# A change to a kernel

A Trainium2 kernel in raw Bass. Each change is traced through the code before it is run; then its result is given, and at the end why.

## The inputs

From the reference program:

~~~python
kernel_name = 'mk_cond_resid_d1_seqx_r4_586c96'
~~~

The reference program's inputs, by name, type and shape:

~~~text
x: float32 [128, 64, 1024]
cond_512: float32 [128, 128]
L0_cond_weights: float32 [4, 64, 64, 3]
L0_cond_biases: float32 [4, 64]
L0_cond_mod_w: float32 [4, 64, 128]
L0_cond_mod_b: float32 [4, 64]
~~~

## The kernel

This version passes the check below. Parts that the changes do not touch are left out, as marked.

~~~python
from contextlib import ExitStack
import concourse.bass as bass
from concourse import mybir
ALU = mybir.AluOpType
ACT = mybir.ActivationFunctionType
F32 = mybir.dt.float32
F32R = mybir.dt.float32r
B = 128
C = 64
NG = 8
NGR = B // NG
Q = 4
NQ = B // Q
EC = 32
K = 513
XR = 3
TR = 2
EPS = 1e-8 * (C * 9)
STAGE_A = [[(0, 0)], [(0, 1), (1, 0)], [(1, 1)]]
STAGE_B = [[0, 1], [0, 1, 2], [0, 1, 2], [2]]
PIECE_SLOT = [0, 0, 1, 2, 3, 4, 5]
def build(nc, xin, xe, l0, a2, b1, q3, ed, wt, mwt, bb, st, out):
    with ExitStack() as ctx:
        def sb(name, shape, dt=F32):
            return ctx.enter_context(nc.sbuf_tensor(name, shape, dt))
        def sem(name):
            return ctx.enter_context(nc.semaphore(name))
        X = sb("X", [128, XR, Q, K])
        T = sb("T", [128, TR, Q, K])
        xh = sb("xh", [128, 2, K + 1], F32R)
        xl = sb("xl", [128, 2, K + 1], F32R)
        zh = sb("zh", [128, 2, 516], F32R)
        zl = sb("zl", [128, 2, 516], F32R)
        Wh = sb("Wh", [128, 2, 4, NG, 2, C], F32R)
        Wl = sb("Wl", [128, 2, 4, NG, 2, C], F32R)
        GT = sb("GT", [128, 4, NG * C])
# ... lines 37 to 39 left out
        Q3f = sb("Q3f", [128, 2, NG * C])
        Q3h = sb("Q3h", [128, 2, NG * C], F32R)
        Q3l = sb("Q3l", [128, 1, NG * C], F32R)
        L0h = sb("L0h", [128, 256], F32R)
        L0l = sb("L0l", [128, 256], F32R)
        A2h = sb("A2h", [128, 512], F32R)
        A2l = sb("A2l", [128, 512], F32R)
        B1h = sb("B1h", [128, 6, 2, C], F32R)
# ... lines 48 to 51 left out
        E = sb("E", [128, 4, 3, 128])
        MW = sb("MW", [128, 4, 128])
        ST = sb("ST", [128, B])
        BB = sb("BB", [128, 2, 4])
        S = sb("S", [128, 4, B])
        AA = sb("AA", [128, 4, B])
        DD = sb("DD", [128, 4, B])
        tmp = sb("tmp", [128, 4, B])
        WSQ = sb("WSQ", [64, 4, 128])
        WSM = sb("WSM", [64, 2, 128])
# ... lines 62 to 64 left out
        D32 = sb("D32", [128, B])
        b0z = sb("b0z", [128, B])
        hb = sb("hb", [128, B])
        cv = sb("cv", [128, B])
        XE = sb("XE", [128, B, 7])
        XS = sb("XS", [128, EC, 7])
        ZE = sb("ZE", [128, EC, 6])
        Y = sb("Y", [128, EC, 10])
        Y1 = sb("Y1", [128, EC, 9])
        Y2 = sb("Y2", [128, EC, 8])
        U = sb("U", [128, EC, 8])
        HH = sb("HH", [128, EC, 8])
        XB = sb("XB", [128, EC, 5])
        EP = sb("EP", [128, B, 2])
        WT = T[0:64, 0].rearrange("p q k -> p (q k)")[:, 0:1536].rearrange("p (l t m) -> p l t m", l=4, t=3)
        SQ = T[0:64, 1].rearrange("p q k -> p (q k)")[:, 0:1536].rearrange("p (l t m) -> p l t m", l=4, t=3)
        b1s = GT[:, 0:3, :].rearrange("p v n -> p (v n)")[:, 0:14 * C].rearrange("p (s i) -> p s i", i=C)
        b1p = Q2f[:, :, :].rearrange("p v n -> p (v n)")
        RR = MW[:, :, :]
        b1w = GT[:, 0:3, :].rearrange("p v n -> p (v n)")
        L0f = GT[:, :, :].rearrange("p v n -> p (v n)")[:, 14 * C:18 * C]
        A2f = GT[:, :, :].rearrange("p v n -> p (v n)")[:, 18 * C:26 * C]
        def psum(name):
            return ctx.enter_context(nc.psum_tensor(name, [128, 512], F32))
        pz = [psum("pz0"), psum("pz1")]
        po = [psum("po0"), psum("po1")]
        pc = [psum("pc0"), psum("pc1")]
        pe_ = psum("pe")
        ps = psum("ps")
        s_in = {n: sem("i_" + n) for n in ("mwt", "st", "bb", "wt", "q3", "a2", "l0", "b1", "ed", "xe")}
        s_x = [sem(f"x{i}") for i in range(XR)]
        s_st = [sem(f"st{i}") for i in range(TR)]
        s_wx, s_wc = sem("wx"), sem("wc")
        s_xh, s_xl, s_zh, s_zl = sem("xh"), sem("xl"), sem("zh"), sem("zl")
        s_z, s_o, s_t = sem("z"), sem("o"), sem("t")
        s_fin = sem("fin")
        s_c, s_ce = sem("c"), sem("ce")
        s_q3f, s_q3h, s_q3l = sem("q3f"), sem("q3h"), sem("q3l")
        s_q2h, s_q2l, s_wh, s_wl = sem("q2h"), sem("q2l"), sem("wh"), sem("wl")
        s_e, s_ed = sem("e"), sem("ed")
        s_pp, s_ch = sem("pp"), sem("ch")
        s_ms = sem("ms")
        s_sq = sem("sq")
        s_sc, s_wh0 = sem("sc"), sem("wh0")
        s_b1 = sem("b1")
        SC_SQ2, SC_A2, SC_SQ, SC_WL, SC_A, SC_B1D, SC_D, SC_HB1, SC_HB2, SC_CV = range(1, 11)
        r32 = lambda ap: ap.bitcast(F32)
        def bc(ap, n):
            return ap.unsqueeze(2).to_broadcast([ap.shape[0], ap.shape[1], n])
        def split_mm(eng, o, wh_, wl_, rh, rl, first, last):
            eng.matmul(o, wh_, rh, start=first, stop=False)
            eng.matmul(o, wh_, rl, start=False, stop=False)
            return eng.matmul(o, wl_, rh, start=False, stop=last)
        def lone_mm(eng, o, wh_, wl_, r, first, last):
            eng.matmul(o, wh_, r, start=first, stop=False)
            return eng.matmul(o, wl_, r, start=False, stop=last)
        def lone_low(eng, h, f):
            return eng.tensor_tensor(h, f, r32(h), ALU.subtract)
# ... lines 123 to 132 left out
        def _(sp):
            for n, dst, src in (("mwt", MW[:], mwt.rearrange("p (l m) -> p l m", l=4)),
                                ("bb", BB[:], bb.rearrange("p (k l) -> p k l", k=2)),
                                ("b1", b1w[:, 0:14 * C], b1),
                                ("q3", q3s[:], q3.rearrange("p (k o) -> p k o", k=2))):
                sp.dma_start(dst, src).then_inc(s_in[n], 16)
            def load(n):
                if n >= XR:
                    sp.wait_ge(s_fin, n - XR + 1)
                sp.dma_start(X[:, n % XR], xin[n * Q:(n + 1) * Q].rearrange("b p k -> p b k")
                             ).then_inc(s_x[n % XR], 16)
            def store(n):
                if n < NQ - 1:
                    sp.wait_ge(s_fin, n + 1)
                    sp.dma_start(out[n * Q:(n + 1) * Q].rearrange("b p k -> p b k"), T[:, n % TR]
                                 ).then_inc(s_st[n % TR], 16)
                    return
                for j in range(Q):
                    sp.wait_ge(s_fin, n + 1 + j)
                    sp.dma_start(out[n * Q + j], T[:, n % TR, j, :]).then_inc(s_st[n % TR], 16)
            load(0)
            sp.dma_start(XE[:], xe).then_inc(s_in["xe"], 16)
            for n in range(1, XR):
                load(n)
            for n in range(NQ):
                store(n)
                if n + XR < NQ:
                    load(n + XR)
            for i in range(TR):
                sp.wait_ge(s_st[i], 16 * (len(range(i, NQ, TR)) + (Q - 1 if (NQ - 1) % TR == i else 0)))
        @block.tensor
        def _(pe):
            def conv_z(b):
                pe.wait_ge(s_xh, b + 1)
                pe.wait_ge(s_xl, b + 1)
                if b >= 2:
                    pe.wait_ge(s_zh, b - 1)
                    pe.wait_ge(s_zl, b - 1)
                for j in range(2):
                    m = split_mm(pe, pz[b % 2][:, :], L0h[:, 128 * j:128 * j + 128], L0l[:, 128 * j:128 * j + 128],
                                 xh[:, b % 2, j:j + 512], xl[:, b % 2, j:j + 512], j == 0, j == 1)
                m.then_inc(s_z, 1)
            def conv_o(b):
                g, i = divmod(b, NG)
                if i == 0:
                    pe.wait_ge(s_wh, 4 * (g + 1))
                    pe.wait_ge(s_wl, 4 * (g + 1))
                    pe.wait_ge(s_wx, 4 * (g + 1))
                    pe.wait_ge(s_wc, 4 * (g + 1))
                pe.wait_ge(s_zh, b + 1)
                pe.wait_ge(s_zl, b + 1)
                if b >= 2:
                    pe.wait_ge(s_t, b - 1)
                for j in range(4):
                    w = [t[:, g % 2, j, i].rearrange("p r o -> p (r o)") for t in (Wh, Wl)]
                    m = split_mm(pe, po[b % 2][:, :], w[0], w[1], zh[:, b % 2, j:j + 512], zl[:, b % 2, j:j + 512],
                                 j == 0, j == 3)
                m.then_inc(s_o, 1)
            def piece(g, k):
                n = 7 * g + k
                o = pc[n % 2][:, :]
                if n >= 2:
                    pe.wait_ge(s_ce, n - 1)
                if k == 0:
                    pe.wait_ge(s_q3h, g + 1)
                    pe.wait_ge(s_q3l, 2 * g + 2)
                if k < 3:
                    prods = STAGE_A[k]
                    for x, (p, d) in enumerate(prods):
                        c0 = 128 * d + 256 * p
                        w = A2h[:, c0:c0 + 128], A2l[:, c0:c0 + 128]
                        if p == 0:
                            m = split_mm(pe, o, *w, Q3h[:, 0, :], Q3l[:, 0, :], x == 0, x == len(prods) - 1)
                        else:
                            m = lone_mm(pe, o, *w, Q3h[:, 1, :], x == 0, x == len(prods) - 1)
                else:
                    v = k - 3
                    need = 3 * g + STAGE_B[v][-1] + 1
                    pe.wait_ge(s_q2h, need)
                    pe.wait_ge(s_q2l, need)
                    for x, p in enumerate(STAGE_B[v]):
                        first, last = x == 0, x == len(STAGE_B[v]) - 1
                        if p < 2:
                            w = [t[:, 2 * v - p + 1].rearrange("p r i -> p (r i)") for t in (B1h, B1l)]
                            m = split_mm(pe, o, *w, Q2h[:, p, :], Q2l[:, p, :], first, last)
                        else:
                            w = [t[:, v - 1].rearrange("p r i -> p (r i)") for t in (B1dh, B1dl)]
                            m = lone_mm(pe, o, *w, Q2h[:, 2, :], first, last)
                m.then_inc(s_c, 1)
            def edge(c, k):
                pe.wait_ge(s_ed, 5 * c + k + 1)
                if k == 0:
                    for t in range(3):
                        m = pe.matmul(pe_[:, 0:5 * EC], E[:, 0, t, :], XS[:, :, t:t + 5], start=t == 0, stop=t == 2)
                elif k == 1:
                    pe.matmul(pe_[:, 0:5 * EC], E[:, 1, 0, :], ZE[:, :, 1:6], start=True, stop=False)
                    pe.matmul(pe_[:, 0:5 * EC], E[:, 1, 2, :], ZE[:, :, 0:5], start=False, stop=True)
                    m = pe.matmul(pe_[:, 5 * EC:9 * EC], E[:, 1, 1, :], ZE[:, :, 1:5], start=True, stop=True)
                elif k == 2:
                    for t in range(3):
                        m = pe.matmul(pe_[:, 0:6 * EC], E[:, 2, t, :], U[:, :, t:t + 6], start=t == 0, stop=t == 2)
                else:
                    for t in range(3):
                        m = pe.matmul(pe_[:, 0:2 * EC], E[:, 3, t, :], XB[:, :, t:t + 3:2], start=t == 0, stop=t == 2)
                m.then_inc(s_e, 1)
            for n in ("mwt", "st"):
                pe.wait_ge(s_in[n], 16)
            for l in range(4):
                m = pe.matmul(ps[:, l * 128:l * 128 + 128], MW[:, l, :], ST[:, :], start=True, stop=True)
            m.then_inc(s_pp, 1)
            pe.wait_ge(s_sc, SC_SQ2)
            pe.matmul(ps[:, 256:384], WSQ[:, 2, :], tmp[0:64, 2, :], start=True, stop=True).then_inc(s_pp, 1)
            pe.wait_ge(s_sc, SC_SQ)
            for l in (0, 1, 3):
                m = pe.matmul(ps[:, l * 128:l * 128 + 128], WSQ[:, l, :], tmp[0:64, l, :], start=True, stop=True)
            m.then_inc(s_pp, 1)
            pe.wait_ge(s_sc, SC_WL)
            piece(0, 0)
            piece(0, 1)
            conv_z(0)
            piece(0, 2)
            pe.wait_ge(s_b1, 7)
            pe.wait_ge(s_sc, SC_B1D)
            for k in range(3, 7):
                piece(0, k)
            pe.wait_ge(s_sc, SC_HB1)
            pe.matmul(ps[:, 0:128], WSM[:, 0, :], tmp[0:64, 0, :], start=True, stop=True).then_inc(s_pp, 1)
            pe.wait_ge(s_sc, SC_HB2)
            pe.matmul(ps[:, 128:256], WSM[:, 1, :], tmp[0:64, 1, :], start=True, stop=True).then_inc(s_pp, 1)
            pe.wait_ge(s_in["ed"], 16)
            for b in range(B):
                g, i = divmod(b, NG)
                if b + 1 < B:
                    conv_z(b + 1)
                conv_o(b)
                if g + 1 < NGR:
                    for k in range(7):
                        if PIECE_SLOT[k] == i:
                            piece(g + 1, k)
                if (g, i) in groups_edge:
                    edge(*groups_edge[(g, i)])
        @block.scalar
        def _(act):
            for n, dst, src in (("st", ST[:], st),
                                ("wt", WT, wt.rearrange("p (l t m) -> p l t m", l=4, t=3)),
                                ("a2", A2f, a2), ("l0", L0f, l0),
                                ("ed", E[:], ed.rearrange("p (l t m) -> p l t m", l=4, t=3))):
                act.dma_start(dst, src).then_inc(s_in[n], 16)
            def x_high(b):
                n = b // Q
                if b % Q == 0:
                    act.wait_ge(s_x[n % XR], 16 * (n // XR + 1))
                if b >= 2:
                    act.wait_ge(s_z, b - 1)
                act.activation(xh[:, b % 2, 0:K], X[:, n % XR, b % Q, :], ACT.Identity,
                               scale=S[:, 0, b:b + 1]).then_inc(s_xh, 1)
            def z_high(b):
                act.wait_ge(s_z, b + 1)
                if b >= 2:
                    act.wait_ge(s_o, b - 1)
                act.activation(zh[:, b % 2, 1:513], pz[b % 2][:, :], ACT.Identity,
                               bias=b0z[:, b:b + 1]).then_inc(s_zh, 1)
            def t_out(b):
                n = b // Q
                act.wait_ge(s_o, b + 1)
                if b % Q == 0 and n >= TR:
                    act.wait_ge(s_st[n % TR], 16 * (n // TR))
                act.activation(T[:, n % TR, b % Q, 1:K], po[b % 2][:, :], ACT.Identity,
                               bias=cv[:, b:b + 1], scale=DD[:, 3, b:b + 1]).then_inc(s_t, 1)
            def q3_high(g):
                act.wait_ge(s_q3f, g + 1)
                if g:
                    act.wait_ge(s_c, 7 * (g - 1) + 3)
                act.copy(Q3h[:, :, :], Q3f[:, :, :]).then_inc(s_q3h, 1)
            def piece(g, k):
                act.wait_ge(s_ce, 7 * g + k + 1)
                if k < 3:
                    if g:
                        act.wait_ge(s_c, 7 * g)
                    act.copy(Q2h[:, k, :], Q2f[:, k, :]).then_inc(s_q2h, 1)
                else:
                    if g >= 2 and k == 3:
                        act.wait_ge(s_o, NG * (g - 1))
                    v, w = k - 3, Wh[:, g % 2]
                    act.copy(w[:, v, :, 0, :], g3(GT[:, v, :])).then_inc(s_wh, 1)
                    if v < 3:
                        act.copy(w[0:64, v + 1, :, 1, :], g3(GT[64:128, v, :]))
                    act.copy(w[64:128, v, :, 1, :], g3(GT[0:64, v, :])).then_inc(s_wx, 1)
            act.wait_ge(s_in["wt"], 16)
            act.activation(SQ[:, 0:2], WT[:, 0:2], ACT.Square)
            act.activation(SQ[:, 3], WT[:, 3], ACT.Square).then_inc(s_sq, 1)
            act.wait_ge(s_in["l0"], 16)
            act.copy(L0h[:], L0f).then_inc(s_wh0, 1)
            act.wait_ge(s_in["a2"], 16)
            act.copy(A2h[:], A2f).then_inc(s_wh0, 1)
            act.wait_ge(s_sc, SC_A2)
            act.activation(RR[:, 2, :], AA[:, 2, :], ACT.Sqrt).then_inc(s_sq, 1)
            act.wait_ge(s_ms, 1)
            x_high(0)
            act.wait_ge(s_b1, 6)
            for h in range(2):
                act.copy(B1h[:, :, h, :], b1s[:, 2 * h:2 * h + 11:2, :]).then_inc(s_wh0, 1)
            for h in range(2):
                for r in range(2):
                    a = 2 + 2 * h + r
                    act.copy(B1dh[64 * r:64 * r + 64, :, h, :], b1s[64 * r:64 * r + 64, a:a + 9:4, :]
                             ).then_inc(s_wh0, 1)
            q3_high(0)
            act.wait_ge(s_sc, SC_A)
            act.activation(RR[:, 0:2, :], AA[:, 0:2, :], ACT.Sqrt)
            act.activation(RR[:, 3, :], AA[:, 3, :], ACT.Sqrt).then_inc(s_sq, 1)
            piece(0, 0)
            piece(0, 1)
            piece(0, 2)
            act.wait_ge(s_sc, SC_D)
            z_high(0)
            x_high(1)
            for k in range(3, 7):
                piece(0, k)
            q3_high(1)
            act.wait_ge(s_sc, SC_CV)
            for b in range(B):
                g, i = divmod(b, NG)
                if b + 2 < B:
                    x_high(b + 2)
                if b + 1 < B:
                    z_high(b + 1)
                if g + 1 < NGR:
                    for k in range(7):
                        if PIECE_SLOT[k] == i - 1:
                            piece(g + 1, k)
                t_out(b)
                if i == 4 and g + 2 < NGR:
                    q3_high(g + 2)
        @block.gpsimd
        def _(pool):
            for t in (zh, zl):
                pool.memset(r32(t[:, :, 0:1]), 0.0)
                pool.memset(r32(t[:, :, 513:516]), 0.0)
            for d in range(2):
                pool.memset(r32(Wh[0:64, d, 0, :, 1, :]), 0.0)
                pool.memset(r32(Wl[0:64, d, 0, :, 1, :]), 0.0)
            pool.memset(b1p[:, 0:14 * C], 0.0)
            for t in (ZE, Y, U, HH):
                last = pool.memset(t[:], 0.0)
            last.then_inc(s_ms, 1)
            pool.wait_ge(s_ms, 1)
            pool.wait_ge(s_in["b1"], 16)
            src, dst = b1w, b1p
            for n in range(1, 7):
                a, e = 2 * C, (6 + n) * C
                pool.tensor_tensor(dst[:, a:e], src[:, a:e], src[:, a - C:e - C], ALU.add).then_inc(s_b1, 1)
                pool.wait_ge(s_b1, n)
                src, dst = dst, src
            pool.wait_ge(s_wh0, 4)
            for h in range(2):
                m = pool.tensor_tensor(B1l[:, :, h, :], b1s[:, 2 * h:2 * h + 11:2, :], r32(B1h[:, :, h, :]),
                                       ALU.subtract)
            m.then_inc(s_b1, 1)
            def q3_full(g):
                pool.wait_ge(s_q3h, g)
                pool.wait_ge(s_q3l, 2 * g)
                for p in range(2):
                    m = pool.tensor_tensor(g3(Q3f[:, p, :]), q3s[:, p, :].unsqueeze(1).to_broadcast([128, NG, C]),
                                           bc(gslice(D32, g), C), ALU.mult)
                m.then_inc(s_q3f, 1)
            def q3_low(g):
                pool.wait_ge(s_q3h, g + 1)
                pool.tensor_tensor(Q3l[:, 0, :], Q3f[:, 0, :], r32(Q3h[:, 0, :]), ALU.subtract).then_inc(s_q3l, 1)
                pool.wait_ge(s_q3l, 2 * g + 1)
                lone_low(pool, Q3h[64:128, 1, :], Q3f[64:128, 1, :]).then_inc(s_q3l, 1)
                pool.wait_ge(s_q3l, 2 * g + 2)
            def piece(g, k):
                if k < 3:
                    pool.wait_ge(s_q2h, 3 * g + k + 1)
                    if k < 2:
                        pool.tensor_tensor(Q2l[:, k, :], Q2f[:, k, :], r32(Q2h[:, k, :]), ALU.subtract
                                           ).then_inc(s_q2l, 1)
                    else:
                        pool.wait_ge(s_q2l, 3 * g + 2)
                        lone_low(pool, Q2h[64:128, 2, :], Q2f[64:128, 2, :]).then_inc(s_q2l, 1)
                        pool.wait_ge(s_q2l, 3 * g + 3)
                else:
                    pool.wait_ge(s_wh, 4 * g + k - 2)
                    v, d = k - 3, g % 2
                    a, h = g3(GT[:, v, :]), r32(Wh[:, d, v, :, 0, :])
                    pool.tensor_tensor(Wl[:, d, v, :, 0, :], a, h, ALU.subtract).then_inc(s_wl, 1)
            for k in range(7):
                piece(0, k)
            q3_full(1)
            q3_low(1)
            pool.wait_ge(s_sc, SC_CV)
            for j in range(TR):
                pool.memset(T[0:64, j, :, 0:1], 0.0)
            for b in range(B):
                g, i = divmod(b, NG)
                if g + 1 < NGR:
                    for k in range(7):
                        if PIECE_SLOT[k] == i - 1:
                            piece(g + 1, k)
                if g + 2 < NGR:
                    if i == 3:
# ... lines 435 to 438 left out
        def _(dve):
            chain = [0]
            def link(ins):
                chain[0] += 1
                ins.then_inc(s_ch, 1)
                dve.wait_ge(s_ch, chain[0])
            def reached(ins):
                ins.then_inc(s_sc, 1)
            tt = dve.tensor_tensor
            bias = lambda l: BB[:, 0, l:l + 1]
            def x_low(b):
                dve.wait_ge(s_xh, b + 1)
                if b >= 2:
                    dve.wait_ge(s_z, b - 1)
                dve.scalar_tensor_tensor(out=xl[:, b % 2, 0:K], in0=X[:, b // Q % XR, b % Q, :],
                                         scalar=S[:, 0, b:b + 1], in1=r32(xh[:, b % 2, 0:K]),
                                         op0=ALU.mult, op1=ALU.subtract).then_inc(s_xl, 1)
            def z_low(b):
                dve.wait_ge(s_zh, b + 1)
                if b >= 2:
                    dve.wait_ge(s_o, b - 1)
                dve.scalar_tensor_tensor(out=zl[:, b % 2, 1:513], in0=pz[b % 2][:, :],
                                         scalar=b0z[:, b:b + 1], in1=r32(zh[:, b % 2, 1:513]),
                                         op0=ALU.add, op1=ALU.subtract).then_inc(s_zl, 1)
            def piece(g, k):
                n = 7 * g + k
                dve.wait_ge(s_c, n + 1)
                src = g3(pc[n % 2][:, :])
                if k < 3:
                    if g:
                        dve.wait_ge(s_q2h, 3 * (g - 1) + k + 1)
                        dve.wait_ge(s_q2l, 3 * (g - 1) + k + 1)
                    tt(g3(Q2f[:, k, :]), src, bc(gslice(D21, g), C), ALU.mult).then_inc(s_ce, 1)
                else:
                    if g:
                        dve.wait_ge(s_wx, 4 * (g - 1) + k - 2)
                        dve.wait_ge(s_wl, 4 * (g - 1) + k - 2)
                    tt(g3(GT[:, k - 3, :]), src, bc(gslice(D10c, g), C), ALU.mult).then_inc(s_ce, 1)
            def cross(g, v):
                w = Wl[:, g % 2]
                dve.wait_ge(s_wl, 4 * g + v + 1)
                if v < 3:
                    dve.tensor_copy(w[0:64, v + 1, :, 1, :], r32(w[64:128, v, :, 0, :]))
                dve.tensor_copy(w[64:128, v, :, 1, :], r32(w[0:64, v, :, 0, :])).then_inc(s_wc, 1)
            def finish(n):
                dve.wait_ge(s_t, Q * (n + 1))
                dve.wait_ge(s_ed, 5 * (n * Q // EC) + 5)
                e = EP[:, n * Q:(n + 1) * Q, :]
                dve.tensor_copy(T[64:128, n % TR, :, 0:512:511], e[64:128])
                link(dve.tensor_copy(T[0:64, n % TR, :, 1:513:511], e[0:64]))
                tt(T[:, n % TR], T[:, n % TR], X[:, n % XR], ALU.add).then_inc(s_fin, 1)
            def finish_last(j):
                n = NQ - 1
                b = n * Q + j
                t = T[:, n % TR, j, :]
                dve.wait_ge(s_t, b + 1)
                dve.wait_ge(s_ed, 5 * (b // EC) + 5)
                dve.tensor_copy(t[64:128, 0:512:511], EP[64:128, b, :])
                link(dve.tensor_copy(t[0:64, 1:513:511], EP[0:64, b, :]))
                tt(t, t, X[:, n % XR, j, :], ALU.add).then_inc(s_fin, 1)
            def edge_in(c):
                cs = slice(c * EC, (c + 1) * EC)
                tt(XS[:], XE[:, cs, :], bc(S[:, 0, cs], 7), ALU.mult).then_inc(s_ed, 1)
            def edge(c, k):
                cs = slice(c * EC, (c + 1) * EC)
                dve.wait_ge(s_e, 4 * c + k + 1)
                lo, hi = slice(0, 64), slice(64, 128)
                if k == 0:
                    v = Y1[:, :, 0:5]
                    link(tt(v, pe_[:, 0:5 * EC].rearrange("p (b n) -> p b n", n=5), bc(b0z[:, cs], 5), ALU.add))
                    tt(ZE[lo, :, 1:6], v[lo], bc(D10[lo, cs], 5), ALU.mult)
                    tt(ZE[hi, :, 0:5], v[hi], bc(D10[hi, cs], 5), ALU.mult).then_inc(s_ed, 1)
                elif k == 1:
                    v = Y1[:, :, :]
                    tt(v[:, :, 0:5], pe_[:, 0:5 * EC].rearrange("p (b n) -> p b n", n=5),
                       bc(S[:, 1, cs], 5), ALU.mult)
                    link(tt(v[:, :, 5:9], pe_[:, 5 * EC:9 * EC].rearrange("p (b n) -> p b n", n=4),
                            bc(S[:, 1, cs], 4), ALU.mult))
                    for h, o in ((lo, 1), (hi, 0)):
                        dve.tensor_scalar(Y[h, :, o:o + 9:2], v[h, :, 0:5], BB[h, 0, 1:2], None, ALU.add)
                        m = dve.tensor_scalar(Y[h, :, o + 1:o + 8:2], v[h, :, 5:9], BB[h, 0, 1:2], None, ALU.add)
                    link(m)
                    link(tt(Y1[:, :, 0:9], Y[:, :, 1:10], Y[:, :, 0:9], ALU.add))
                    link(tt(Y2[:, :, 0:8], Y1[:, :, 1:9], Y1[:, :, 0:8], ALU.add))
                    link(tt(Y1[:, :, 0:7], Y2[:, :, 1:8], Y2[:, :, 0:7], ALU.add))
                    for h, o in ((lo, 1), (hi, 0)):
                        m = dve.scalar_tensor_tensor(out=U[h, :, o:o + 7], in0=Y1[h, :, 0:7], scalar=0.25,
                                                     in1=bc(S[h, 2, cs], 7), op0=ALU.mult, op1=ALU.mult)
                    m.then_inc(s_ed, 1)
                elif k == 2:
                    v = Y1[:, :, 0:6]
                    link(tt(v, pe_[:, 0:6 * EC].rearrange("p (b n) -> p b n", n=6), bc(DD[:, 2, cs], 6), ALU.mult))
                    for h, o in ((lo, 2), (hi, 0)):
                        m = dve.tensor_scalar(HH[h, :, o:o + 6], v[h], BB[h, 0, 2:3], None, ALU.add)
                    link(m)
                    link(tt(Y1[:, :, 0:7], HH[:, :, 1:8], HH[:, :, 0:7], ALU.add))
                    link(tt(Y2[:, :, 0:6], Y1[:, :, 1:7], Y1[:, :, 0:6], ALU.add))
                    link(tt(Y1[:, :, 0:5], Y2[:, :, 1:6], Y2[:, :, 0:5], ALU.add))
                    dve.scalar_tensor_tensor(out=XB[:], in0=Y1[:, :, 0:5], scalar=0.125, in1=bc(S[:, 3, cs], 5),
                                             op0=ALU.mult, op1=ALU.mult).then_inc(s_ed, 1)
                else:
                    v = Y1[:, :, 0:2]
                    link(tt(v, pe_[:, 0:2 * EC].rearrange("p (b n) -> p b n", n=2), bc(DD[:, 3, cs], 2), ALU.mult))
                    for h, n in ((lo, 0), (hi, 1)):
                        dve.tensor_scalar(EP[hi, cs, n:n + 1], v[h, :, 0:1], BB[h, 0, 3:4], None, ALU.add)
                        m = dve.tensor_scalar(EP[lo, cs, n:n + 1], v[h, :, 1:2], BB[h, 0, 3:4], None, ALU.add)
                    m.then_inc(s_ed, 1)
            def newton(l):
                link(tt(tmp[:, l], RR[:, l], RR[:, l], ALU.mult))
                link(tt(tmp[:, l], tmp[:, l], AA[:, l], ALU.mult))
                link(dve.tensor_scalar(tmp[:, l], tmp[:, l], -0.5, 1.5, ALU.mult, ALU.add))
                link(tt(DD[:, l], tmp[:, l], RR[:, l], ALU.mult))
# ... lines 551 to 555 left out
            dve.wait_ge(s_in["bb"], 16)
            dve.wait_ge(s_pp, 1)
            link(tt(S[:], psv, bc(BB[:, 1, :], B), ALU.add))
            reached(tt(tmp[:, 2], S[:, 2], S[:, 2], ALU.mult))
            tt(tmp[:, 0:2], S[:, 0:2], S[:, 0:2], ALU.mult)
            tt(tmp[:, 3], S[:, 3], S[:, 3], ALU.mult)
            dve.wait_ge(s_pp, 2)
            reached(dve.tensor_scalar(AA[:, 2], psv[:, 2], EPS, None, ALU.add))
            dve.wait_ge(s_sq, 1)
            tt(WSQ[:, 0:2], SQ[:, 0:2, 0], SQ[:, 0:2, 1], ALU.add)
            link(tt(WSQ[:, 3], SQ[:, 3, 0], SQ[:, 3, 1], ALU.add))
            tt(WSQ[:, 0:2], WSQ[:, 0:2], SQ[:, 0:2, 2], ALU.add)
            reached(tt(WSQ[:, 3], WSQ[:, 3], SQ[:, 3, 2], ALU.add))
            dve.wait_ge(s_sq, 2)
            link(dve.reciprocal(RR[:, 2], RR[:, 2]))
            newton(slice(2, 3))
            link(tt(D32[:], DD[:, 2], S[:, 3], ALU.mult))
            dve.wait_ge(s_in["q3"], 16)
            for p in range(2):
                m = tt(g3(Q3f[:, p, :]), q3s[:, p, :].unsqueeze(1).to_broadcast([128, NG, C]),
                       bc(gslice(D32, 0), C), ALU.mult)
            m.then_inc(s_q3f, 1)
            dve.wait_ge(s_wh0, 2)
            tt(L0l[:], L0f, r32(L0h[:]), ALU.subtract)
            reached(tt(A2l[:], A2f, r32(A2h[:]), ALU.subtract))
            dve.wait_ge(s_pp, 3)
            dve.tensor_scalar(AA[:, 0:2], psv[:, 0:2], EPS, None, ALU.add)
            reached(dve.tensor_scalar(AA[:, 3], psv[:, 3], EPS, None, ALU.add))
            dve.wait_ge(s_q3h, 1)
            tt(Q3l[:, 0, :], Q3f[:, 0, :], r32(Q3h[:, 0, :]), ALU.subtract).then_inc(s_q3l, 1)
            lone_low(dve, Q3h[64:128, 1, :], Q3f[64:128, 1, :]).then_inc(s_q3l, 1)
            tt(D21[:], S[:, 1], S[:, 2], ALU.mult)
            x_low(0)
            dve.wait_ge(s_sq, 3)
            link(dve.reciprocal(RR[:, 0:2], RR[:, 0:2]))
            dve.wait_ge(s_b1, 6)
            piece(0, 0)
            link(tt(tmp[:, 0:2], RR[:, 0:2], RR[:, 0:2], ALU.mult))
            link(tt(tmp[:, 0:2], tmp[:, 0:2], AA[:, 0:2], ALU.mult))
            dve.wait_ge(s_wh0, 8)
            for h in range(2):
                for r in range(2):
                    a, t = 2 + 2 * h + r, slice(64 * r, 64 * r + 64)
                    m = tt(B1dl[t, :, h, :], b1s[t, a:a + 9:4, :], r32(B1dh[t, :, h, :]), ALU.subtract)
            reached(m)
            piece(0, 1)
            link(dve.tensor_scalar(tmp[:, 0:2], tmp[:, 0:2], -0.5, 1.5, ALU.mult, ALU.add))
            link(tt(DD[:, 0:2], tmp[:, 0:2], RR[:, 0:2], ALU.mult))
            link(dve.scalar_tensor_tensor(out=D10c[:], in0=DD[:, 0], scalar=1.0 / 32.0, in1=DD[:, 1],
                                          op0=ALU.mult, op1=ALU.mult))
            piece(0, 2)
            link(tt(b0z[:], AA[:, 0], DD[:, 0], ALU.mult))
            reached(dve.tensor_scalar(b0z[:], b0z[:], bias(0), None, ALU.mult))
            dve.wait_ge(s_ms, 1)
            z_low(0)
            link(tt(WSM[:], WT[:, 2:4, 0], WT[:, 2:4, 1], ALU.add))
            tt(WSM[:], WSM[:], WT[:, 2:4, 2], ALU.add)
            reached(dve.tensor_scalar(tmp[:, 0, :], S[:, 2, :], bias(1), 2.0, ALU.mult, ALU.mult))
            x_low(1)
            piece(0, 3)
            piece(0, 4)
            cross(0, 0)
            piece(0, 5)
            cross(0, 1)
            piece(0, 6)
            cross(0, 2)
            dve.wait_ge(s_pp, 4)
            link(tt(hb[:], ps[:, 0:128], DD[:, 2, :], ALU.mult))
            link(dve.tensor_scalar(hb[:], hb[:], bias(2), None, ALU.add))
            reached(tt(tmp[:, 1, :], hb[:], S[:, 3, :], ALU.mult))
            cross(0, 3)
            link(dve.reciprocal(RR[:, 3], RR[:, 3]))
            newton(slice(3, 4))
            dve.wait_ge(s_pp, 5)
            link(tt(cv[:], ps[:, 128:256], DD[:, 3, :], ALU.mult))
            reached(dve.tensor_scalar(cv[:], cv[:], bias(3), None, ALU.add))
            tt(D10[:], DD[:, 0], DD[:, 1], ALU.mult)
            dve.wait_ge(s_in["xe"], 16)
            edge_in(0)
            for b in range(B + 1):
                g, i = divmod(b, NG)
                if b + 2 < B:
                    x_low(b + 2)
                if b + 1 < B:
                    z_low(b + 1)
                if g + 1 < NGR:
                    for k in range(7):
                        if PIECE_SLOT[k] == i - 1:
                            piece(g + 1, k)
                    for k in range(3, 7):
                        if PIECE_SLOT[k] == i - 2:
                            cross(g + 1, k - 3)
                pg, pi = divmod(b - 1, NG)
                if (pg, pi) in groups_edge:
                    c, k = groups_edge[(pg, pi)]
                    edge(c, k)
                    if k == 3 and c + 1 < B // EC:
                        edge_in(c + 1)
                if b == 6:
                    finish(0)
                elif b > 6 and b % Q == 0 and b < B:
                    finish(b // Q - 1)
                if b > B - Q:
                    finish_last(b - 1 - (B - Q))
def layouts(x, cond_512, w, bia, mw, mb):
    import numpy as np
    f = np.float32
    B, C, L = x.shape
    xp = np.zeros((B, C, L + 2), f); xp[:, :, 1:L + 1] = x
    xin = np.ascontiguousarray(xp.reshape(B, C, L // 2 + 1, 2).transpose(0, 3, 1, 2)).reshape(B, 128, L // 2 + 1)
    xe = np.concatenate([xp[:, :, 0:7], xp[:, :, L - 5:L + 2]], axis=1).transpose(1, 0, 2)
    l0 = np.zeros((2, C, 2, 2, C), f)
    for j in range(2):
        for r in range(2):
# ... lines 670 to 672 left out
    a2 = np.zeros((2, C, 8, C), f)
# ... lines 674 to 699 left out
_ORDER = ["xin", "xe", "l0", "a2", "b1", "q3", "ed", "wt", "mwt", "bb", "st"]
def kernel(x, cond_512, L0_cond_weights, L0_cond_biases, L0_cond_mod_w, L0_cond_mod_b):
# ... lines 702 to 709 left out
    args = [nc.dram_tensor(f"in_{n}", d[n].shape, F32, kind="ExternalInput").ap() for n in _ORDER]
    out = nc.dram_tensor("out_0", (B, 128, K), F32, kind="ExternalOutput").ap()
# ... lines 712 to 716 left out
~~~

## The check

Each version is built for the chip and then run in the instruction-level simulator with its race detector on. The run must end, and the outputs must be finite and agree with the reference within bounds. A version can fail by a data race, a semaphore race, a deadlock, NaN or inf, wrong values, a read of memory that it has not written, or a refusal by the build. The simulator fills memory that was never written with NaN and refuses most reads of bytes that still belong to an earlier tile. The race detector takes semaphore waits and drains, with what follows from them, as order. Queue order serves between TensorE's matmuls and transposes, except in the row-tile case below; on another engine it does not order a compute instruction's write after an earlier compute instruction's read, whatever the distance. It also counts as data races, when nothing orders them, two engines on one PSUM bank and 32-partition quadrant, reads included; two matmuls from different row tiles of one tiling mode into one bank and quadrant; and two Pool instructions in which different Q7 cores both read or both write the same 16 partitions, the cores being counted from each operand's start partition. A wait on an engine's compute instruction covers its earlier compute instructions. Most reads of SBUF or PSUM bytes last written under another tensor's name are refused, padding included.

## Change 1, to the kernel above

~~~diff
--- before.py
+++ after.py
@@ -9,12 +9,12 @@
 C = 64
 NG = 8
 NGR = B // NG
-Q = 4
+Q = 2
 NQ = B // Q
 EC = 32
 K = 513
-XR = 3
-TR = 2
+XR = 5
+TR = 3
 EPS = 1e-8 * (C * 9)
 STAGE_A = [[(0, 0)], [(0, 1), (1, 0)], [(1, 1)]]
 STAGE_B = [[0, 1], [0, 1, 2], [0, 1, 2], [2]]
@@ -27,8 +27,11 @@
             return ctx.enter_context(nc.semaphore(name))
         X = sb("X", [128, XR, Q, K])
         T = sb("T", [128, TR, Q, K])
-        xh = sb("xh", [128, 2, K + 1], F32R)
-        xl = sb("xl", [128, 2, K + 1], F32R)
+        D = sb("D", [128, 2, 2, 256])
+        xh = sb("xh", [128, 2, 768], F32R)
+        xl = sb("xl", [128, 2, 768], F32R)
+        M1 = sb("M1", [128, 2, 256])
+        zf = sb("zf", [128, 512])
         zh = sb("zh", [128, 2, 516], F32R)
         zl = sb("zl", [128, 2, 516], F32R)
         Wh = sb("Wh", [128, 2, 4, NG, 2, C], F32R)
@@ -40,8 +43,8 @@
         Q3f = sb("Q3f", [128, 2, NG * C])
         Q3h = sb("Q3h", [128, 2, NG * C], F32R)
         Q3l = sb("Q3l", [128, 1, NG * C], F32R)
-        L0h = sb("L0h", [128, 256], F32R)
-        L0l = sb("L0l", [128, 256], F32R)
+        L0h = sb("L0h", [128, 384], F32R)
+        L0l = sb("L0l", [128, 384], F32R)
         A2h = sb("A2h", [128, 512], F32R)
         A2l = sb("A2l", [128, 512], F32R)
         B1h = sb("B1h", [128, 6, 2, C], F32R)
@@ -67,23 +70,24 @@
         hb = sb("hb", [128, B])
         cv = sb("cv", [128, B])
         XE = sb("XE", [128, B, 7])
-        XS = sb("XS", [128, EC, 7])
         ZE = sb("ZE", [128, EC, 6])
         Y = sb("Y", [128, EC, 10])
-        Y1 = sb("Y1", [128, EC, 9])
-        Y2 = sb("Y2", [128, EC, 8])
         U = sb("U", [128, EC, 8])
         HH = sb("HH", [128, EC, 8])
-        XB = sb("XB", [128, EC, 5])
         EP = sb("EP", [128, B, 2])
-        WT = T[0:64, 0].rearrange("p q k -> p (q k)")[:, 0:1536].rearrange("p (l t m) -> p l t m", l=4, t=3)
-        SQ = T[0:64, 1].rearrange("p q k -> p (q k)")[:, 0:1536].rearrange("p (l t m) -> p l t m", l=4, t=3)
+        Tw = T[0:64].rearrange("p s q k -> p (s q k)")
+        WT = Tw[:, 0:1536].rearrange("p (l t m) -> p l t m", l=4, t=3)
+        SQ = Tw[:, 1536:3072].rearrange("p (l t m) -> p l t m", l=4, t=3)
+        edge_buf = lambda t, a, n: t[:].rearrange("p l b -> p (l b)")[:, a * EC:(a + n) * EC].rearrange(
+            "p (b n) -> p b n", n=n)
+        Y1, XS = edge_buf(AA, 0, 9), edge_buf(AA, 9, 7)
+        Y2, XB = edge_buf(tmp, 0, 8), edge_buf(tmp, 8, 5)
         b1s = GT[:, 0:3, :].rearrange("p v n -> p (v n)")[:, 0:14 * C].rearrange("p (s i) -> p s i", i=C)
         b1p = Q2f[:, :, :].rearrange("p v n -> p (v n)")
         RR = MW[:, :, :]
         b1w = GT[:, 0:3, :].rearrange("p v n -> p (v n)")
-        L0f = GT[:, :, :].rearrange("p v n -> p (v n)")[:, 14 * C:18 * C]
-        A2f = GT[:, :, :].rearrange("p v n -> p (v n)")[:, 18 * C:26 * C]
+        L0f = GT[:, :, :].rearrange("p v n -> p (v n)")[:, 14 * C:20 * C]
+        A2f = GT[:, :, :].rearrange("p v n -> p (v n)")[:, 20 * C:28 * C]
         def psum(name):
             return ctx.enter_context(nc.psum_tensor(name, [128, 512], F32))
         pz = [psum("pz0"), psum("pz1")]
@@ -91,11 +95,15 @@
         pc = [psum("pc0"), psum("pc1")]
         pe_ = psum("pe")
         ps = psum("ps")
+        pm = [ps[:, 0:256], ps[:, 256:512]]
         s_in = {n: sem("i_" + n) for n in ("mwt", "st", "bb", "wt", "q3", "a2", "l0", "b1", "ed", "xe")}
         s_x = [sem(f"x{i}") for i in range(XR)]
         s_st = [sem(f"st{i}") for i in range(TR)]
         s_wx, s_wc = sem("wx"), sem("wc")
         s_xh, s_xl, s_zh, s_zl = sem("xh"), sem("xl"), sem("zh"), sem("zl")
+        s_d = sem("d")
+        s_m, s_m1, s_zf = sem("m"), sem("m1"), sem("zf")
+        s_l0s, s_l0h = sem("l0s"), sem("l0h")
         s_z, s_o, s_t = sem("z"), sem("o"), sem("t")
         s_fin = sem("fin")
         s_c, s_ce = sem("c"), sem("ce")
@@ -166,11 +174,14 @@
                 pe.wait_ge(s_xh, b + 1)
                 pe.wait_ge(s_xl, b + 1)
                 if b >= 2:
-                    pe.wait_ge(s_zh, b - 1)
-                    pe.wait_ge(s_zl, b - 1)
-                for j in range(2):
-                    m = split_mm(pe, pz[b % 2][:, :], L0h[:, 128 * j:128 * j + 128], L0l[:, 128 * j:128 * j + 128],
-                                 xh[:, b % 2, j:j + 512], xl[:, b % 2, j:j + 512], j == 0, j == 1)
+                    pe.wait_ge(s_zf, b - 1)
+                h, l = xh[:, b % 2], xl[:, b % 2]
+                o = pz[b % 2]
+                split_mm(pe, pm[b % 2], L0h[:, 256:384], L0l[:, 256:384], h[:, 512:768], l[:, 512:768], True, True
+                         ).then_inc(s_m, 1)
+                for e in range(2):
+                    c, d = slice(128 * e, 128 * e + 128), slice(256 * e, 256 * e + 256)
+                    m = split_mm(pe, o[:, d], L0h[:, c], L0l[:, c], h[:, d], l[:, d], True, True)
                 m.then_inc(s_z, 1)
             def conv_o(b):
                 g, i = divmod(b, NG)
@@ -249,6 +260,7 @@
             pe.wait_ge(s_sc, SC_WL)
             piece(0, 0)
             piece(0, 1)
+            pe.wait_ge(s_sc, SC_A)
             conv_z(0)
             piece(0, 2)
             pe.wait_ge(s_b1, 7)
@@ -256,14 +268,15 @@
             for k in range(3, 7):
                 piece(0, k)
             pe.wait_ge(s_sc, SC_HB1)
-            pe.matmul(ps[:, 0:128], WSM[:, 0, :], tmp[0:64, 0, :], start=True, stop=True).then_inc(s_pp, 1)
+            pe.matmul(pe_[:, 0:128], WSM[:, 0, :], tmp[0:64, 0, :], start=True, stop=True).then_inc(s_pp, 1)
             pe.wait_ge(s_sc, SC_HB2)
-            pe.matmul(ps[:, 128:256], WSM[:, 1, :], tmp[0:64, 1, :], start=True, stop=True).then_inc(s_pp, 1)
+            pe.matmul(pe_[:, 128:256], WSM[:, 1, :], tmp[0:64, 1, :], start=True, stop=True).then_inc(s_pp, 1)
             pe.wait_ge(s_in["ed"], 16)
+            conv_z(1)
             for b in range(B):
                 g, i = divmod(b, NG)
-                if b + 1 < B:
-                    conv_z(b + 1)
+                if b + 2 < B:
+                    conv_z(b + 2)
                 conv_o(b)
                 if g + 1 < NGR:
                     for k in range(7):
@@ -275,7 +288,7 @@
         def _(act):
             for n, dst, src in (("st", ST[:], st),
                                 ("wt", WT, wt.rearrange("p (l t m) -> p l t m", l=4, t=3)),
-                                ("a2", A2f, a2), ("l0", L0f, l0),
+                                ("a2", A2f, a2), ("l0", L0f[:, 0:256], l0),
                                 ("ed", E[:], ed.rearrange("p (l t m) -> p l t m", l=4, t=3))):
                 act.dma_start(dst, src).then_inc(s_in[n], 16)
             def x_high(b):
@@ -284,14 +297,21 @@
                     act.wait_ge(s_x[n % XR], 16 * (n // XR + 1))
                 if b >= 2:
                     act.wait_ge(s_z, b - 1)
-                act.activation(xh[:, b % 2, 0:K], X[:, n % XR, b % Q, :], ACT.Identity,
-                               scale=S[:, 0, b:b + 1]).then_inc(s_xh, 1)
+                sc = S[:, 0, b:b + 1]
+                act.activation(xh[:, b % 2, 512:768], X[:, n % XR, b % Q, 1:512:2], ACT.Identity, scale=sc)
+                act.wait_ge(s_d, b + 1)
+                act.activation(xh[:, b % 2, 0:512], D[:, b % 2].rearrange("p e m -> p (e m)"), ACT.Identity,
+                               scale=sc).then_inc(s_xh, 1)
+            def z_common(b):
+                act.wait_ge(s_m, b + 1)
+                if b >= 2:
+                    act.wait_ge(s_zf, b - 1)
+                act.activation(M1[:, b % 2], pm[b % 2], ACT.Identity, bias=b0z[:, b:b + 1]).then_inc(s_m1, 1)
             def z_high(b):
-                act.wait_ge(s_z, b + 1)
+                act.wait_ge(s_zf, b + 1)
                 if b >= 2:
                     act.wait_ge(s_o, b - 1)
-                act.activation(zh[:, b % 2, 1:513], pz[b % 2][:, :], ACT.Identity,
-                               bias=b0z[:, b:b + 1]).then_inc(s_zh, 1)
+                act.copy(zh[:, b % 2, 1:513], zf[:]).then_inc(s_zh, 1)
             def t_out(b):
                 n = b // Q
                 act.wait_ge(s_o, b + 1)
@@ -322,13 +342,13 @@
             act.activation(SQ[:, 0:2], WT[:, 0:2], ACT.Square)
             act.activation(SQ[:, 3], WT[:, 3], ACT.Square).then_inc(s_sq, 1)
             act.wait_ge(s_in["l0"], 16)
-            act.copy(L0h[:], L0f).then_inc(s_wh0, 1)
+            act.copy(L0h[:, 0:256], L0f[:, 0:256]).then_inc(s_wh0, 1)
             act.wait_ge(s_in["a2"], 16)
             act.copy(A2h[:], A2f).then_inc(s_wh0, 1)
             act.wait_ge(s_sc, SC_A2)
             act.activation(RR[:, 2, :], AA[:, 2, :], ACT.Sqrt).then_inc(s_sq, 1)
-            act.wait_ge(s_ms, 1)
-            x_high(0)
+            act.wait_ge(s_l0s, 1)
+            act.copy(L0h[:, 256:384], L0f[:, 256:384]).then_inc(s_l0h, 1)
             act.wait_ge(s_b1, 6)
             for h in range(2):
                 act.copy(B1h[:, :, h, :], b1s[:, 2 * h:2 * h + 11:2, :]).then_inc(s_wh0, 1)
@@ -338,6 +358,7 @@
                     act.copy(B1dh[64 * r:64 * r + 64, :, h, :], b1s[64 * r:64 * r + 64, a:a + 9:4, :]
                              ).then_inc(s_wh0, 1)
             q3_high(0)
+            x_high(0)
             act.wait_ge(s_sc, SC_A)
             act.activation(RR[:, 0:2, :], AA[:, 0:2, :], ACT.Sqrt)
             act.activation(RR[:, 3, :], AA[:, 3, :], ACT.Sqrt).then_inc(s_sq, 1)
@@ -345,18 +366,24 @@
             piece(0, 1)
             piece(0, 2)
             act.wait_ge(s_sc, SC_D)
+            z_common(0)
+            act.wait_ge(s_ms, 1)
             z_high(0)
             x_high(1)
             for k in range(3, 7):
                 piece(0, k)
+            x_high(2)
+            z_common(1)
             q3_high(1)
             act.wait_ge(s_sc, SC_CV)
             for b in range(B):
                 g, i = divmod(b, NG)
-                if b + 2 < B:
-                    x_high(b + 2)
                 if b + 1 < B:
                     z_high(b + 1)
+                if b + 3 < B:
+                    x_high(b + 3)
+                if b + 2 < B:
+                    z_common(b + 2)
                 if g + 1 < NGR:
                     for k in range(7):
                         if PIECE_SLOT[k] == i - 1:
@@ -384,6 +411,16 @@
                 pool.tensor_tensor(dst[:, a:e], src[:, a:e], src[:, a - C:e - C], ALU.add).then_inc(s_b1, 1)
                 pool.wait_ge(s_b1, n)
                 src, dst = dst, src
+            def differences(b):
+                n = b // Q
+                if b % Q == 0:
+                    pool.wait_ge(s_x[n % XR], 16 * (n // XR + 1))
+                if b >= 2:
+                    pool.wait_ge(s_xl, b - 1)
+                x = X[:, n % XR, b % Q, :]
+                pool.tensor_tensor(D[:, b % 2, 0, :], x[:, 0:511:2], x[:, 1:512:2], ALU.subtract)
+                pool.tensor_tensor(D[:, b % 2, 1, :], x[:, 2:513:2], x[:, 1:512:2], ALU.subtract).then_inc(s_d, 1)
+            differences(0)
             pool.wait_ge(s_wh0, 4)
             for h in range(2):
                 m = pool.tensor_tensor(B1l[:, :, h, :], b1s[:, 2 * h:2 * h + 11:2, :], r32(B1h[:, :, h, :]),
@@ -417,15 +454,22 @@
                     v, d = k - 3, g % 2
                     a, h = g3(GT[:, v, :]), r32(Wh[:, d, v, :, 0, :])
                     pool.tensor_tensor(Wl[:, d, v, :, 0, :], a, h, ALU.subtract).then_inc(s_wl, 1)
-            for k in range(7):
+            for k in range(3):
+                piece(0, k)
+            differences(1)
+            differences(2)
+            for k in range(3, 7):
                 piece(0, k)
             q3_full(1)
             q3_low(1)
+            differences(3)
             pool.wait_ge(s_sc, SC_CV)
             for j in range(TR):
                 pool.memset(T[0:64, j, :, 0:1], 0.0)
             for b in range(B):
                 g, i = divmod(b, NG)
+                if b + 4 < B:
+                    differences(b + 4)
                 if g + 1 < NGR:
                     for k in range(7):
                         if PIECE_SLOT[k] == i - 1:
@@ -450,16 +494,26 @@
                 dve.wait_ge(s_xh, b + 1)
                 if b >= 2:
                     dve.wait_ge(s_z, b - 1)
-                dve.scalar_tensor_tensor(out=xl[:, b % 2, 0:K], in0=X[:, b // Q % XR, b % Q, :],
-                                         scalar=S[:, 0, b:b + 1], in1=r32(xh[:, b % 2, 0:K]),
+                sc = S[:, 0, b:b + 1]
+                dve.scalar_tensor_tensor(out=xl[:, b % 2, 512:768], in0=X[:, b // Q % XR, b % Q, 1:512:2],
+                                         scalar=sc, in1=r32(xh[:, b % 2, 512:768]),
+                                         op0=ALU.mult, op1=ALU.subtract)
+                dve.scalar_tensor_tensor(out=xl[:, b % 2, 0:512], in0=D[:, b % 2].rearrange("p e m -> p (e m)"),
+                                         scalar=sc, in1=r32(xh[:, b % 2, 0:512]),
                                          op0=ALU.mult, op1=ALU.subtract).then_inc(s_xl, 1)
+            def z_full(b):
+                dve.wait_ge(s_z, b + 1)
+                dve.wait_ge(s_m1, b + 1)
+                if b >= 1:
+                    dve.wait_ge(s_zh, b)
+                    dve.wait_ge(s_zl, b)
+                tt(zf[:].rearrange("p (m e) -> p m e", e=2), pz[b % 2][:, :].rearrange("p (e m) -> p m e", e=2),
+                   bc(M1[:, b % 2], 2), ALU.add).then_inc(s_zf, 1)
             def z_low(b):
                 dve.wait_ge(s_zh, b + 1)
                 if b >= 2:
                     dve.wait_ge(s_o, b - 1)
-                dve.scalar_tensor_tensor(out=zl[:, b % 2, 1:513], in0=pz[b % 2][:, :],
-                                         scalar=b0z[:, b:b + 1], in1=r32(zh[:, b % 2, 1:513]),
-                                         op0=ALU.add, op1=ALU.subtract).then_inc(s_zl, 1)
+                tt(zl[:, b % 2, 1:513], zf[:], r32(zh[:, b % 2, 1:513]), ALU.subtract).then_inc(s_zl, 1)
             def piece(g, k):
                 n = 7 * g + k
                 dve.wait_ge(s_c, n + 1)
@@ -576,7 +630,8 @@
                        bc(gslice(D32, 0), C), ALU.mult)
             m.then_inc(s_q3f, 1)
             dve.wait_ge(s_wh0, 2)
-            tt(L0l[:], L0f, r32(L0h[:]), ALU.subtract)
+            tt(L0f[:, 256:384], L0f[:, 0:128], L0f[:, 128:256], ALU.add).then_inc(s_l0s, 1)
+            tt(L0l[:, 0:256], L0f[:, 0:256], r32(L0h[:, 0:256]), ALU.subtract)
             reached(tt(A2l[:], A2f, r32(A2h[:]), ALU.subtract))
             dve.wait_ge(s_pp, 3)
             dve.tensor_scalar(AA[:, 0:2], psv[:, 0:2], EPS, None, ALU.add)
@@ -585,6 +640,8 @@
             tt(Q3l[:, 0, :], Q3f[:, 0, :], r32(Q3h[:, 0, :]), ALU.subtract).then_inc(s_q3l, 1)
             lone_low(dve, Q3h[64:128, 1, :], Q3f[64:128, 1, :]).then_inc(s_q3l, 1)
             tt(D21[:], S[:, 1], S[:, 2], ALU.mult)
+            dve.wait_ge(s_l0h, 1)
+            tt(L0l[:, 256:384], L0f[:, 256:384], r32(L0h[:, 256:384]), ALU.subtract)
             x_low(0)
             dve.wait_ge(s_sq, 3)
             link(dve.reciprocal(RR[:, 0:2], RR[:, 0:2]))
@@ -606,6 +663,7 @@
             piece(0, 2)
             link(tt(b0z[:], AA[:, 0], DD[:, 0], ALU.mult))
             reached(dve.tensor_scalar(b0z[:], b0z[:], bias(0), None, ALU.mult))
+            z_full(0)
             dve.wait_ge(s_ms, 1)
             z_low(0)
             link(tt(WSM[:], WT[:, 2:4, 0], WT[:, 2:4, 1], ALU.add))
@@ -620,24 +678,28 @@
             piece(0, 6)
             cross(0, 2)
             dve.wait_ge(s_pp, 4)
-            link(tt(hb[:], ps[:, 0:128], DD[:, 2, :], ALU.mult))
+            link(tt(hb[:], pe_[:, 0:128], DD[:, 2, :], ALU.mult))
             link(dve.tensor_scalar(hb[:], hb[:], bias(2), None, ALU.add))
             reached(tt(tmp[:, 1, :], hb[:], S[:, 3, :], ALU.mult))
             cross(0, 3)
             link(dve.reciprocal(RR[:, 3], RR[:, 3]))
             newton(slice(3, 4))
             dve.wait_ge(s_pp, 5)
-            link(tt(cv[:], ps[:, 128:256], DD[:, 3, :], ALU.mult))
+            link(tt(cv[:], pe_[:, 128:256], DD[:, 3, :], ALU.mult))
             reached(dve.tensor_scalar(cv[:], cv[:], bias(3), None, ALU.add))
+            z_full(1)
+            x_low(2)
             tt(D10[:], DD[:, 0], DD[:, 1], ALU.mult)
             dve.wait_ge(s_in["xe"], 16)
             edge_in(0)
             for b in range(B + 1):
                 g, i = divmod(b, NG)
-                if b + 2 < B:
-                    x_low(b + 2)
                 if b + 1 < B:
                     z_low(b + 1)
+                if b + 3 < B:
+                    x_low(b + 3)
+                if b + 2 < B:
+                    z_full(b + 2)
                 if g + 1 < NGR:
                     for k in range(7):
                         if PIECE_SLOT[k] == i - 1:
@@ -651,9 +713,10 @@
                     edge(c, k)
                     if k == 3 and c + 1 < B // EC:
                         edge_in(c + 1)
-                if b == 6:
+                if b == 5:
                     finish(0)
-                elif b > 6 and b % Q == 0 and b < B:
+                    finish(1)
+                elif b > 5 and b % Q == 0 and b < B:
                     finish(b // Q - 1)
                 if b > B - Q:
                     finish_last(b - 1 - (B - Q))
~~~

### Trace

1. Hunks in order.
- Constants: Q=2, NQ=64, XR=5, TR=3.
- SBUF: new D, M1, zf; xh/xl become 768 wide; L0h/L0l become 384 wide.
- XS, Y1 become views of AA; Y2, XB views of tmp; WT/SQ are views of flattened T; L0f is GT[896:1280], A2f is GT[1280:1792].
- PSUM: `pm = [ps[:, 0:256], ps[:, 256:512]]`. New semaphores s_d, s_m, s_m1, s_zf, s_l0s, s_l0h.
- PE: conv_z writes pm[b%2] (s_m), then two halves of pz (s_z), and waits on s_zf. New wait SC_A. The WSM matmuls move to pe_. conv_z(1) moves ahead of the loop; the loop runs conv_z(b+2).
- ACT: x_high in two parts (s_d); new z_common reads pm; z_high copies zf; third L0h block; loop reordered.
- Pool: differences(b) writes D.
- DVE: x_low in two parts; new z_full; z_low reads zf; third L0f/L0l block; hb/cv read pe_; finish schedule changed.

2. SBUF change per partition, in bytes. X: 24624 to 20520 (−4104). T: 16416 to 12312 (−4104). D +4096. xh, xl: 2×(6144−4112) = +4064. M1 +2048, zf +2048, L0h/L0l +1024. Removed XS, Y1, Y2, XB: 29×32×4 = −3712. Net +1360. The total cannot be formed, since lines 37–39, 48–51 and 62–64 are left out. PSUM stays at eight tensors.

3. Views. Tw has 3×2×513 = 3078 columns and SQ ends at 3072. AA views need 16×32 = 512 of 512; tmp views need 13×32 = 416 of 512. GT has 2048 columns and A2f ends at 1792. All in bounds. M1, zf and D are SBUF; z_full takes one PSUM input; Pool touches no PSUM.

4. Arithmetic. The old z[k] = W0·x[k] + W1·x[k+1]. Even k=2m: W0(x[2m]−x[2m+1]) + (W0+W1)x[2m+1]. Odd k=2m+1: W1(x[2m+2]−x[2m+1]) + (W0+W1)x[2m+1]. D[.,0] and D[.,1] match e=0 and e=1, and `x[:, 2:513:2]` has 256 elements. z_full interleaves "(e m)" into "(m e)" and adds M1, which carries b0z. The algebra agrees. Each group of split_mm finishes before the next `start=True` in its bank, and the Trainium skill, "PSUM — Partial Sum Buffer", states that such a start clears bits and leaves data, so finished halves survive.

5. pm banks. `ps` is [128, 512] fp32, 2 KiB per partition: one bank. pm[0] and pm[1] are two column halves of that bank on all four quadrants. The writer is conv_z(b) on PE; the reader is z_common(b) on ACT. The same page states that two engines collide on one bank and quadrant even at disjoint columns, and the check counts this as a data race. Question: is conv_z(b+1)'s write of one half ordered against z_common(b)'s read of the other?

6. First trips.
- conv_z(0) follows `pe.wait_ge(s_sc, SC_A)`, which covers DVE's reads of psv. Ordered.
- z_common(0) reads pm[0]. conv_z(1) waits s_xh≥2, from x_high(1), issued on ACT after z_common(0); a wait on a compute instruction covers earlier compute instructions of that engine. Ordered.
- z_common(1) waits s_m≥2 and reads pm[1]. ACT order is `x_high(2)`, `z_common(1)`, `q3_high(1)`.
- conv_z(2), in PE loop b=0, writes pm[0]. It waits s_xh≥3 (x_high(2), issued before z_common(1)), s_xl≥3 and s_zf≥1. s_xl≥3 comes from `x_low(2)`, which follows `z_full(1)` on DVE, and z_full(1) waited s_m1≥2. So z_common(1) is complete before conv_z(2). Ordered through DVE.

7. Steady trips. DVE loop order is z_low(b+1), x_low(b+3), z_full(b+2). Take b=0: x_low(3) is issued before z_full(2). conv_z(3), in PE loop b=1, writes pm[1] and waits:
- s_xh≥4: x_high(3), ACT loop b=0, issued before z_common(2), so it does not cover it.
- s_xl≥4: x_low(3), which waited s_xh≥4 and s_z≥2; earlier DVE waits reach s_m1≥2 only.
- s_zf≥2: z_full(1), covering z_common(1) only.
Between conv_z(2) and conv_z(3) PE runs conv_o(0), waiting s_zh≥1, s_zl≥1 and the group-0 weight counts, then piece(1,0) and piece(1,1). These wait s_ce≥6, s_ce≥7, s_q3h≥2 and s_q3l≥4, all raised by prologue work before z_common(2). An edge step at (0,0), if groups_edge has one (definition left out), waits s_ed≥1 from edge_in(0), also before z_full(2).
In the other direction z_common(2) waits s_m≥3 (conv_z(2)) and s_zf≥1; nothing there follows conv_z(3). So the ACT read of ps[:, 0:256] in z_common(2) and the PE write of ps[:, 256:512] in conv_z(3) have no order. Middle trip: conv_z(65) waits s_zf≥64, covering z_common(63); z_common(64) is uncovered, since s_t≥62 from conv_o(62)'s wait `s_t ≥ b−1`=61 reaches only earlier ACT trips. The pair recurs up to conv_z(127) against z_common(126).

8. Deadlock before that point? x_high(0) waits s_d≥1; differences(0) follows the b1 chain and needs only s_x[0]. S is covered by the earlier SC_A2 wait. `act.wait_ge(s_l0s, 1)` is met by DVE after s_wh0≥2 and s_q3f. differences(1) runs after pool pieces 0–2; differences(2) waits s_xl≥1, met by x_low(0). x_high(2) waits s_z≥1 and s_d≥3. z_common(1) waits conv_z(1), behind SC_HB2 (hb chain on DVE, which needs ACT pieces already issued). q3_high(1) now sits behind z_common(1); pool's q3_full(1) needs only group 0. differences(3) waits s_xl≥2, met by x_low(1). z_full(1) waits s_zh≥1, s_zl≥1. No cycle appears up to conv_z(3).

9. L0 third block. DVE writes L0f[256:384] after s_wh0≥2, which follows the l0 DMA wait on ACT. ACT copies after s_l0s; DVE's L0l third block precedes x_low(0), whose s_xl covers it for PE. GT[:, 2] is rewritten by piece(0,5), after PE work that followed s_xl≥1. Closed.

10. zf and D. z_full(b) waits s_zh≥b and s_zl≥b before overwriting zf. differences(b) waits s_xl≥b−1, and x_low(b−2) waited on x_high(b−2). z_common waits s_zf≥b−1 before reusing M1. pz reuse waits s_zf≥b−1. All closed.

11. AA and tmp aliases. edge_in(0) writes XS (AA columns 288–511). The DVE reads in `newton(slice(3, 4))` are covered by link waits; ACT's Sqrt reads are covered by s_sq≥3. Y2 in tmp is written after s_pp≥5 was waited. The names stay AA and tmp. pe_ reads for hb and cv precede edge_in(0), whose s_ed gates PE's edge writes.

12. Finish schedule. finish(0) and finish(1) at b=5, finish(2) at b=6, up to finish(62) at b=126, finish_last at 127 and 128. t_out(6) waits store(0), freed at DVE b=5. differences(10), pool b=6, needs load(5) after s_fin≥1. finish(0) waits s_ed≥5, which depends on groups_edge; partly left out: kernel, layouts. These points come after conv_z(3) in any case.

13. Weighing. The unordered pair of step 7 rests on semaphore structure alone, so it stands on every schedule and is met at PE trip b=1, with no cycle found ahead of it. A space refusal from +1360 bytes is possible but unsupported by printed lines. The forecast is a data race: a PSUM bank conflict on `ps` between z_common(2) and conv_z(3).

Verdict before the run: it fails with a data race (chance of passing: 6 in 100).

### Result

The version failed with a data race.

~~~text
PsumBankConflict: PSUM bank conflict (core 0): PE WRITE(ps) and the earlier Activation READ(ps) both use PSUM bank 7, partitions 0-31, and nothing orders them: the earlier instruction is Activation instruction #48 and engine PE is only synchronized with Activation instructions through #47.
Prior Instruction I-4813 : ACT Activation wait:S[zf]>=1 out=[dt.float32@M1_set:[[512, 128], [1, 256]]] in=[dt.float32@ps_set:[[512, 128], [1, 256]], dt.float32@b0z_set+2:[[128, 128], [1, 1]], 1, 0] func=ActivationFunctionType.Identity  update:S[m1]++1
Current Instruction I-456 :  PE Matmult wait:S[zf]>=2 out=[dt.float32@ps_set+256:[[512, 128], [1, 256]]] in=[dt.float32r@xh_set+1280:[[1536, 128], [1, 256]], dt.float32r@L0h_set+256:[[384, 128], [1, 128]]] start_tensor_calc=True stop_tensor_calc=False tile_size=(128, 128) tile_position=(0, 0) 
~~~

## Trying a fix

Step 7 found this fault: the message's ACT read is `z_common(2)` (`S[zf]>=1`, ps columns 0-255), and its PE write is `conv_z(3)` (`S[zf]>=2`, `ps_set+256`), both in bank 7. The repair must order every `conv_z(b)` after `z_common(b - 1)`, through `s_m1`.

~~~diff
--- before.py
+++ after.py
@@ -176,4 +176,6 @@
                 if b >= 2:
                     pe.wait_ge(s_zf, b - 1)
+                if b >= 1:
+                    pe.wait_ge(s_m1, b)
                 h, l = xh[:, b % 2], xl[:, b % 2]
                 o = pz[b % 2]
~~~

With `s_m1 >= b`, PE writes either half of `ps` only after the previous `z_common` has read the other; `s_m` already orders the opposite direction. `z_common(b - 1)` needs `conv_z(b - 1)` and `s_zf >= b - 2`, both reachable before `conv_z(b)`, so no cycle appears. The remaining risk is the earlier `finish` schedule against the left-out `groups_edge`: a DVE wait on its own later `s_ed` increment would deadlock. A pass remains more likely. Chance of passing: 77 in 100.

The patched version failed with a data race.

~~~text
RaceCondition: Serialization hazard (Pool instruction with Q7 core 4 reading SBUF partitions 64-79 then Pool instruction with Q7 core 0 reading SBUF partitions 64-79): the earlier instruction is Pool instruction #56 and engine Pool is only synchronized with Pool instructions through #54 when the current instruction issues; two Q7 cores both reading, or both writing, the same 16 SBUF partitions at the same time can corrupt data and hang the Pool engine (seen on trn2 hardware). Make the Pool engine wait for the earlier instruction's completion before it issues the current one.
Earlier instruction:
I-7072 :  PL TensorTensor out=[dt.float32@D_set+256:[[1024, 128], [1, 256]]] in=[dt.float32@X_set+3080:[[5130, 128], [2, 256]], dt.float32@X_set+3079:[[5130, 128], [2, 256]]] op=AluOpType.subtract  update:S[d]++1
Current instruction:
[cut]
~~~

### A second try, on top of the first

The first fault is gone; a second that it hid now shows. The earlier instruction, Pool #56, writes `D_set+256` and reads X from element 3079 = 3·1026 + 1, slot 3 and even trip, with `s_d`: first met, the second subtraction of `differences(6)`, issued in Pool trip b=2. The current instruction is cut. After it `PIECE_SLOT[2] == i - 1` issues `piece(1, 2)`. Its `s_q2l >= 5` comes from `piece(1, 1)` of trip 1 and covers neither subtraction, which fits the bound of #54. Its `lone_low` starts at partition 64, so core 0 reads partitions that core 4 reads in `differences(6)`. Change 1 set this off by putting `differences(b + 4)` there. Pool must await its own `s_d` first. Waiting inside `differences` covers every call; `q3_low` already waits for its full-height subtraction before its own `lone_low`.

~~~diff
--- before.py
+++ after.py
@@ -423,4 +423,5 @@
                 pool.tensor_tensor(D[:, b % 2, 0, :], x[:, 0:511:2], x[:, 1:512:2], ALU.subtract)
                 pool.tensor_tensor(D[:, b % 2, 1, :], x[:, 2:513:2], x[:, 1:512:2], ALU.subtract).then_inc(s_d, 1)
+                pool.wait_ge(s_d, b + 1)
             differences(0)
             pool.wait_ge(s_wh0, 4)
~~~

Calls run in order b = 0 to 127 with one increment each, so `s_d >= b + 1` is Pool's own latest count and covers both subtractions before any partition-64 operand. It depends on nothing later, so it adds no cycle. `lone_low` is already followed by a wait, which closes the reverse order. The risk left is the `finish` schedule at b=5, or at a later edge chunk, against the left-out `groups_edge`. A pass is more likely than not. Chance of passing: 75 in 100.

The patched version passed the check.

The pass confirms that the two waits together suffice. The run of the first patch stopped at the Pool fault, so it showed the bank fault gone only up to that point. The patched version was not run on a chip. The deadlock feared over the left-out `groups_edge` did not occur. The patch cures both faults but adds more order than needed: `differences` now waits in every trip, although `piece(g + 1, 2)` follows it unguarded only where i is 2. A wait before that `lone_low` would keep the other overlaps.

## Why change 1 failed

`pm` lies in one PSUM bank. The rule is in the check and in the Trainium skill, "PSUM — Partial Sum Buffer": two engines on one bank and quadrant collide even at disjoint columns. Before the change, `pz0` and `pz1` were whole banks, and no printed ACT line read `ps`. A chip would be harmed when the two overlap: that page reports PSUM_COLLISION and wrong reads.

The second fault falls under the check's rule on Pool: two Q7 cores may not both read, or both write, the same 16 partitions without order, and cores are counted from each operand's start partition. Before the change, each `lone_low` in the Pool code directly followed a wait on the last full-height instruction before it, through `s_q2l` or `s_q3l`. `differences` slipped a later one in between. The hazard is real on trn2.

The trace in hindsight. Steps 5 and 7 decided the first fault: one bank for both halves, and no wait one trip back.

Step 7 holds one false figure in the middle trip: "s_t≥62". conv_o(62) waits s_t≥61, which covers t_out(60) and so z_common(62); z_common(64) stays uncovered as stated.

Steps 7 and 12 leaned on the left-out `groups_edge`, and step 2 on left-out buffers. The first message confirms that no edge wait ordered the pair. The +1360 bytes recount correctly and the build accepted them, which settles step 13's space doubt. The patched version keeps the finish schedule of step 12 and ended in the simulator.

The trace missed the second fault. Step 10's "All closed" weighed the bytes of D but not the Q7 cores. The wait of piece 2 on `s_q2l` reaches piece 1 of the trip before, while `differences(b + 4)` now comes after that piece.

To carry over. When a PSUM double buffer is made from two column halves of one bank, check that the matmul into one half is ordered, directly or through other waits, against the other engine's read of the other half from the previous trip. Order that reaches only two trips back is not enough, and the steady loop needs tracing as well as the prologue. When new Pool work is put into a loop, check the start partitions of the Pool instructions before and after it. Where different Q7 cores would both read or both write the same 16 partitions, a wait or an explicit drain must still come between the two instructions.
